# A change to a kernel

A Trainium2 kernel in Tile for eight cores. Each change is traced through the code before it is run; then its result is given, and at the end why.

## The inputs

From the reference program:

~~~python
kernel_name = 'mk_prb_d1_jaxref_r4_f2e13b'
~~~

The reference program's inputs, by name, type and shape, before any split over the cores:

~~~text
L0_attn_x: bfloat16 [16, 512, 256]
L0_attn_w_qkv: bfloat16 [768, 256]
L0_attn_w_out: bfloat16 [256, 256]
L0_ffn_wqkv: bfloat16 [2, 256, 1536]
L0_ffn_q_scale: bfloat16 [2, 64]
L0_ffn_k_scale: bfloat16 [2, 64]
L0_ffn_wo: bfloat16 [2, 512, 256]
L0_ffn_ln_g: bfloat16 [2, 256]
L0_ffn_ln_b: bfloat16 [2, 256]
L0_ffn_w1: bfloat16 [2, 256, 1364]
L0_ffn_b1: bfloat16 [2, 1364]
L0_ffn_w2: bfloat16 [2, 682, 256]
L0_ffn_b2: bfloat16 [2, 256]
~~~

## The kernel

This version passes the check below.

~~~python
import numpy as np
import ml_dtypes
import concourse.bass as bass
import concourse.tile as tile
from concourse import mybir
BF = mybir.dt.bfloat16
F32 = mybir.dt.float32
AF = mybir.ActivationFunctionType
OP = mybir.AluOpType
AX = mybir.AxisListType
CORES = ("core_a", "core_b", "hbm")
NS = 2
L = 512
NT = 4
HID = 682
SHIFT = 30.0
MASKED = -3.0e38
def input_shard_spec():
    return {"L0_attn_x": (CORES, None, None)}
def _bf(a):
    return np.ascontiguousarray(np.asarray(a, dtype=np.float32).astype(ml_dtypes.bfloat16))
def _consts():
    c = {}
    c["ident"] = _bf(np.eye(128))
    d = np.zeros((128, 128), np.float32)
    for b in range(4):
        for i in range(32):
            for j in range(32):
                if i % 16 == j % 16:
                    d[32 * b + i, 32 * b + j] = 1.0
    c["dup"] = _bf(d)
    e0 = np.zeros((128, 128), np.float32)
    e0[0, :] = 1.0
    c["row0"] = _bf(e0)
    c["cmask"] = _bf(np.tile(np.where(np.arange(128)[:, None] > np.arange(128)[None, :], -1e30, 0.0), (1, 2)))
    half = 8
    inv = 1.0 / 10000.0 ** (np.arange(half) / half)
    ang = np.arange(L)[:, None] * inv[None, :]
    cs = np.concatenate([np.cos(ang), np.cos(ang)], -1).T
    sn = np.concatenate([np.sin(ang), np.sin(ang)], -1).T
    blk = np.concatenate([cs, sn], 0)
    c["rope_a"] = _bf(np.tile(blk, (4, 1)))
    hi = np.arange(0, 64, 2, dtype=np.float64)
    inv = 1.0 / 10000.0 ** (hi / 64)
    t = np.arange(L, dtype=np.float64)
    fr = t[:, None] * inv[None, :]
    fr = np.concatenate([fr, fr], -1)
    base = (hi + 0.4 * 64) / (1.4 * 64)
    power = (t - L // 2) / 64.0
    sc = base[None, :] ** power[:, None]
    sc = np.concatenate([sc, sc], -1)
    sgn = np.concatenate([-np.ones(32), np.ones(32)])[None, :]
    tab = np.stack([np.stack([np.cos(fr) * sc, np.cos(fr) / sc], 1),
                    np.stack([sgn * np.sin(fr) * sc, sgn * np.sin(fr) / sc], 1)], 1)
    tab = tab.reshape(NT, 128, 2, 2, 64).transpose(1, 0, 2, 3, 4)
    c["xpos"] = np.ascontiguousarray(tab.astype(np.float32).reshape(128, NT * 256))
    return c
class Kern:
    def __init__(self, tc, ins, outs):
        self.tc, self.nc, self.ins, self.out = tc, tc.nc, ins, outs[0]
    def load(self, pool):
        nc, ins = self.nc, self.ins
        C = _consts()
        Q = [nc.sync, nc.scalar]
        def ext(name, shape, view, dt=BF, q=0, dst=None):
            t = pool.tile(shape, dt, name=name)
            Q[q].dma_start(out=t[:] if dst is None else dst(t), in_=view)
            return t
        def const(name, shape, dt, q):
            return ext(name, shape, nc.inline_tensor(C[name], name="c_" + name)[:, :], dt, q)
        self.x0 = pool.tile([128, NS, NT, 256], BF, name="x0")
        xv = ins["L0_attn_x"][:, :, :].rearrange("s (t p) c -> p s t c", p=128)
        self.lw = [{}, {}]
        def wqkv(l, q):
            self.lw[l]["wqkv"] = ext(f"wqkv{l}", [128, 2, 1536], ins["L0_ffn_wqkv"][l].rearrange("(c p) e -> p c e", p=128), q=q)
        def sc(l, q):
            t = pool.tile([128, 2, 64], BF, name=f"sc{l}")
            for i, n in enumerate(["L0_ffn_q_scale", "L0_ffn_k_scale"]):
                Q[q].dma_start(out=t[:, i, :], in_=ins[n][l:l + 1, :].partition_broadcast(128))
            self.lw[l]["sc"] = t
        def rest(l, q):
            w = self.lw[l]
            w["wo"] = ext(f"wo{l}", [128, 4, 256], ins["L0_ffn_wo"][l].rearrange("(c p) e -> p c e", p=128), q=q)
            r = pool.tile([18, 128], BF, name=f"vrow{l}")
            nc.vector.memset(r[:], 0.0)
            b1 = ins["L0_ffn_b1"]
            for a in range(2):
                o = a * HID
                Q[q].dma_start(out=r[a * 6:a * 6 + 5, :], in_=b1[l, o:o + 640].rearrange("(c p) -> c p", p=128))
                Q[q].dma_start(out=r[a * 6 + 5:a * 6 + 6, :42], in_=b1[l:l + 1, o + 640:o + 682])
            for i, n in enumerate(["L0_ffn_ln_g", "L0_ffn_ln_b", "L0_ffn_b2"]):
                Q[q].dma_start(out=r[12 + 2 * i:14 + 2 * i, :], in_=ins[n][l, :].rearrange("(c p) -> c p", p=128))
            w["vrow"] = r
            w["w1"] = pool.tile([128, 2, 2, HID], BF, name=f"w1{l}")
            for kc in range(2):
                Q[q].dma_start(out=w["w1"][:, kc],
                               in_=ins["L0_ffn_w1"][l][kc * 128:(kc + 1) * 128, :].rearrange("p (a e) -> p a e", a=2))
            w["w2"] = pool.tile([128, 6, 256], BF, name=f"w2{l}")
            Q[q].dma_start(out=w["w2"][:, 0:5, :], in_=ins["L0_ffn_w2"][l][0:640, :].rearrange("(c p) e -> p c e", p=128))
            Q[q].dma_start(out=w["w2"][:42, 5, :], in_=ins["L0_ffn_w2"][l][640:682, :])
        self.bias = {}
        for n, v in (("eps", 1e-5), ("rs", 0.5 * 30 * float(np.log(2.0))), ("sh", -SHIFT)):
            t = pool.tile([128, 1], F32, name="bias_" + n)
            nc.vector.memset(t[:], v)
            self.bias[n] = t
        nc.sync.dma_start(out=self.x0[:, 0], in_=xv[:, 0])
        self.ident = const("ident", [128, 128], BF, 1)
        nc.sync.dma_start(out=self.x0[:, 1], in_=xv[:, 1])
        wqkv(0, 0)
        self.wqkvn = ext("wqkvn", [128, 6, 256], ins["L0_attn_w_qkv"][:, :].rearrange("(c p) d -> p c d", p=128), q=1)
        sc(0, 0)
        self.xpos = const("xpos", [128, NT * 256], F32, 0)
        self.rope_a = const("rope_a", [128, L], BF, 1)
        self.dup = const("dup", [128, 128], BF, 1)
        self.cmask = const("cmask", [128, 256], BF, 0)
        rest(0, 0)
        sc(1, 0)
        wqkv(1, 0)
        self.woutn = ext("woutn", [128, 2, 256], ins["L0_attn_w_out"][:, :].rearrange("(c p) d -> p c d", p=128))
        self.row0 = const("row0", [128, 128], BF, 0)
        rest(1, 0)
        self.b2row = pool.tile([128, 256], BF, name="b2row")
        nc.gpsimd.memset(self.b2row[:], 0.0)
        nc.sync.dma_start(out=self.b2row[0:1, :], in_=ins["L0_ffn_b2"][1:2, :])
        self.rall = pool.tile([128, 2, 256], F32, name="rall")
        self.tab = [pool.tile([128, NT, 2, 2, 64], BF, name=f"tab{l}") for l in range(2)]
        self.wqk_a = pool.tile([128, 2, 32, 32], BF, name="wqk_a")
        self.wv_a = pool.tile([128, 2, 256], BF, name="wv_a")
        self.wout_a = pool.tile([128, 2, 256], BF, name="wout_a")
    def prep_attn(self, sm):
        nc = self.nc
        for dc in range(2):
            pt = sm.tile([128, 6, 128], BF, name="sm")
            for ec in range(6):
                nc.tensor.transpose(pt[:, ec, :], self.wqkvn[:, ec, dc * 128:(dc + 1) * 128], self.ident[:])
            qk = pt[:, 0:4, :].rearrange("p c (h d) -> p (c h) d", d=16)
            nc.vector.tensor_copy(self.wqk_a[:, dc, :, 0:16], qk)
            nc.vector.tensor_scalar_mul(self.wqk_a[:, dc, :, 16:24], qk[:, :, 8:16], -1.0)
            nc.vector.tensor_copy(self.wqk_a[:, dc, :, 24:32], qk[:, :, 0:8])
            nc.vector.tensor_copy(self.wv_a[:, dc, :], pt[:, 4:6, :].rearrange("p c e -> p (c e)"))
    def prep_out(self, sm):
        nc = self.nc
        pt = sm.tile([128, 2, 2, 128], BF, name="sm")
        for dc in range(2):
            for ec in range(2):
                nc.tensor.transpose(pt[:, dc, ec, :], self.woutn[:, ec, dc * 128:(dc + 1) * 128], self.ident[:])
        nc.vector.tensor_copy(self.wout_a[:], pt[:].rearrange("p a b c -> p a (b c)"))
    def prep_tab(self, l):
        nc, w, t = self.nc, self.lw[l], self.tab[l]
        xp = self.xpos[:].rearrange("p (t a b d) -> p t a b d", t=NT, a=2, b=2)
        for a in range(2):
            nc.gpsimd.tensor_tensor(t[:, :, 0, a, :], xp[:, :, 0, a, :],
                                    w["sc"][:, a:a + 1, :].to_broadcast([128, NT, 64]), OP.mult)
            for hf in range(2):
                nc.gpsimd.tensor_tensor(t[:, :, 1, a, hf * 32:hf * 32 + 32], xp[:, :, 1, a, hf * 32:hf * 32 + 32],
                                        w["sc"][:, a:a + 1, 32 - hf * 32:64 - hf * 32].to_broadcast([128, NT, 32]), OP.mult)
    def prep_vec(self, l, pool, sm):
        nc, w = self.nc, self.lw[l]
        pt = sm.tile([128, 18], BF, name="sm")
        nc.tensor.transpose(pt[:], w["vrow"][:], self.ident[:18, :18])
        w["vecf"] = pool.tile([128, 18], F32, name=f"vecf{l}")
        nc.vector.tensor_copy(w["vecf"][:], pt[:])
    def rstd(self, pool, var, n):
        nc = self.nc
        ln = pool.tile([128, n], F32, name="ln_" + str(n))
        r = pool.tile([128, n], F32, name="rstd_" + str(n))
        nc.scalar.activation(ln[:], var, AF.Ln, bias=self.bias["eps"][:])
        nc.scalar.activation(r[:], ln[:], AF.Exp, scale=-0.5)
        return r
    def body(self, safe, pers, work, big, sm, emit_out):
        nc, tc = self.nc, self.tc
        pre = "s" if safe else "f"
        xT = [[pers.tile([128, 2, 1 + L], BF, name=f"{pre}xT{l}{s}") for s in range(NS)] for l in range(2)]
        oT = [pers.tile([128, 4, 1 + L], BF, name=f"{pre}oT{s}") for s in range(NS)]
        v65 = [pers.tile([128, NT, 8, 65], BF, name=f"{pre}v65_{s}") for s in range(NS)]
        v17 = [pers.tile([128, NT, 16, 17], BF, name=f"{pre}v17_{s}") for s in range(NS)]
        aoT = [pers.tile([128, 2, L], BF, name=f"{pre}aoT{s}") for s in range(NS)]
        on_a = [pers.tile([128, NT, 256], BF, name=f"{pre}ona{s}") for s in range(NS)]
        for s in range(NS):
            for l in range(2):
                nc.gpsimd.memset(xT[l][s][:, :, 0:1], 0.0)
            nc.gpsimd.memset(oT[s][:, :, 0:1], 0.0)
            nc.gpsimd.memset(v65[s][:, :, :, 64:65], 1.0)
            nc.gpsimd.memset(v17[s][:, :, :, 16:17], 1.0)
        def ln0(s):
            mv = work.tile([128, NT, 2], F32, name="mv0")
            for t in range(NT):
                st = work.tile([128, 6], F32, name="bst0")
                nc.vector.bn_stats(st[:], self.x0[:, s, t, :])
                nc.vector.bn_aggr(mv[:, t, :], st[:])
            r = self.rstd(work, mv[:, :, 1], NT)
            for h in range(2):
                pt = sm.tile([128, 2, 2, 128], BF, name="sm")
                for t in (2 * h, 2 * h + 1):
                    xn = work.tile([128, 256], BF, name="xn")
                    nc.vector.tensor_scalar(xn[:], self.x0[:, s, t, :], mv[:, t, 0:1], r[:, t:t + 1], OP.subtract, OP.mult)
                    for c in range(2):
                        nc.tensor.transpose(pt[:, c, t - 2 * h, :], xn[:, c * 128:(c + 1) * 128], self.ident[:])
                nc.scalar.copy(xT[0][s][:, :, 1 + h * 256:257 + h * 256], pt[:].rearrange("p c a t -> p c (a t)"))
        def attn_v(s):
            x = xT[0][s]
            for t in range(NT):
                pv = sm.tile([128, 256], F32, name="sm")
                for c in range(2):
                    nc.tensor.matmul(pv[:], x[:, c, 1 + t * 128:129 + t * 128], self.wv_a[:, c, :], start=c == 0, stop=c == 1)
                nc.vector.tensor_copy(v17[s][:, t, :, 0:16], pv[:].rearrange("p (h d) -> p h d", d=16))
        def attn_pre(s, g):
            x = xT[0][s]
            hat = []
            for w in range(2):
                pq = sm.tile([128, L], F32, name="sm")
                for c in range(2):
                    wt = self.wqk_a[:, c, w * 16 + g * 4:w * 16 + g * 4 + 4, :].rearrange("p h d -> p (h d)")
                    nc.tensor.matmul(pq[:], wt, x[:, c, 1:1 + L], start=c == 0, stop=c == 1)
                hq = work.tile([128, L], BF, name=f"hat{w}")
                nc.vector.tensor_tensor(hq[:], pq[:], self.rope_a[:], OP.mult)
                hat.append(hq)
            pk = sm.tile([128, L], F32, name="sm")
            nc.tensor.matmul(pk[:], self.dup[:], hat[1][:], start=True, stop=True)
            kd = work.tile([128, L], BF, name="kd")
            nc.vector.tensor_copy(kd[:], pk[:])
            P = [work.tile([128, NT, 2, L], BF, name=f"Pa{p}") for p in range(2)]
            return s, g, hat[0], kd, P
        def attn_exp(G, i):
            s, g, qh, kd, P = G
            kt, p = i // 2, i % 2
            S = big.tile([128, 2, L], F32, name="big")
            if not safe:
                for r in range(2):
                    b = 64 * p + 32 * r
                    nc.tensor.matmul(S[:, r, :], kd[b:b + 32, kt * 128:(kt + 1) * 128], qh[b:b + 32, :],
                                     start=True, stop=True, tile_position=(b, 0))
                nc.scalar.activation(P[p][:, kt], S[:], AF.Exp, scale=0.25, bias=self.bias["sh"][:])
                return
            for r in range(2):
                b = 64 * p + 32 * r
                nc.tensor.matmul(S[:, r, :], qh[b:b + 32, kt * 128:(kt + 1) * 128], kd[b:b + 32, :],
                                 start=True, stop=True, tile_position=(b, 0))
            for r in range(2):
                m = work.tile([128, 1], F32, name="m_s")
                nc.vector.tensor_reduce(m[:], S[:, r, :], axis=AX.X, op=OP.max)
                nc.vector.tensor_scalar_mul(m[:], m[:], -0.25)
                E = work.tile([128, L], BF, name="E_s")
                nc.scalar.activation(E[:], S[:, r, :], AF.Exp, scale=0.25, bias=m[:])
                pt = sm.tile([128, NT, 128], BF, name="sm")
                for k2 in range(NT):
                    nc.tensor.transpose(pt[:, k2, :], E[:, k2 * 128:(k2 + 1) * 128], self.ident[:])
                nc.vector.tensor_copy(P[p][:, :, r, kt * 128:(kt + 1) * 128], pt[:])
        def attn_post(G):
            s, g, _, _, P = G
            po = sm.tile([128, NT, 4, 17], F32, name="sm")
            for p in range(2):
                for r in range(2):
                    h = g * 4 + p * 2 + r
                    for qt in range(NT):
                        for kt in range(NT):
                            nc.tensor.matmul(po[:, qt, p * 2 + r, :], P[p][:, kt, r, qt * 128:(qt + 1) * 128],
                                             v17[s][:, kt, h, :], start=kt == 0, stop=kt == NT - 1)
            ra = self.rall[:, s, g * 16:g * 16 + 16].rearrange("p (q h) -> p q h", q=NT)
            nc.vector.reciprocal(ra, po[:, :, :, 16])
            nc.vector.tensor_tensor(on_a[s][:, :, g * 64:g * 64 + 64].rearrange("p q (h d) -> p q h d", d=16),
                                    po[:, :, :, 0:16], ra.unsqueeze(3).to_broadcast([128, NT, 4, 16]), OP.mult)
            if g == 3:
                attn_fin(s)
        def attn_fin(s):
            for t in range(NT):
                pt = sm.tile([128, 2, 128], BF, name="sm")
                for c in range(2):
                    nc.tensor.transpose(pt[:, c, :], on_a[s][:, t, c * 128:(c + 1) * 128], self.ident[:])
                nc.vector.tensor_copy(aoT[s][:, :, t * 128:(t + 1) * 128], pt[:])
        qkT = [pers.tile([128, 8, L], BF, name=f"{pre}qkT{s}") for s in range(NS)]
        hnT = [pers.tile([128, 2, L], BF, name=f"{pre}hnT{s}") for s in range(NS)]
        def s1q(l, s, t, d):
            w, x = self.lw[l], xT[l][s]
            d["xs"] = xs = [x[:, 0, 1 + t * 128:129 + t * 128], x[:, 1, t * 128:128 + t * 128]]
            d["sq"] = work.tile([128, 16, 64], BF, name="sq")
            d["pq"] = []
            d["ss"] = work.tile([128, 16], F32, name="ss")
            for a in range(2):
                pq = sm.tile([128, 8, 64], F32, name="sm")
                for c in range(2):
                    nc.tensor.matmul(pq[:].rearrange("p h d -> p (h d)"), xs[c], w["wqkv"][:, c, a * 512:(a + 1) * 512], start=c == 0, stop=c == 1)
                nc.scalar.activation(d["sq"][:, a * 8:a * 8 + 8, :], pq[:], AF.Square)
                d["pq"].append(pq)
            half = work.tile([128, 16, 32], BF, name="half")
            nc.gpsimd.tensor_tensor(half[:], d["sq"][:, :, 0:32], d["sq"][:, :, 32:64], OP.add)
            nc.vector.tensor_reduce(d["ss"][:], half[:], axis=AX.X, op=OP.add)
            nc.vector.tensor_scalar_max(d["ss"][:], d["ss"][:], 1e-24)
        def s1v(l, s, t, d):
            w, xs = self.lw[l], d["xs"]
            pv = sm.tile([128, 512], F32, name="sm")
            for c in range(2):
                nc.tensor.matmul(pv[:], xs[c], w["wqkv"][:, c, 1024:1536], start=c == 0, stop=c == 1)
            nc.scalar.copy(v65[s][:, t, :, 0:64], pv[:].rearrange("p (h d) -> p h d", d=64))
        def s1b(l, s, t, d):
            lg = work.tile([128, 16], F32, name="lg")
            nc.scalar.activation(lg[:], d["ss"][:], AF.Ln, scale=float(2.0 ** 30))
            rn = work.tile([128, 16], F32, name="rn")
            nc.scalar.activation(rn[:], lg[:], AF.Exp, scale=-0.5, bias=self.bias["rs"][:])
            qn = work.tile([128, 16, 64], BF, name="qn")
            for a in range(2):
                nc.vector.tensor_tensor(qn[:, a * 8:a * 8 + 8, :], d["pq"][a][:],
                                        rn[:, a * 8:a * 8 + 8].unsqueeze(2).to_broadcast([128, 8, 64]), OP.mult)
            A = work.tile([128, 2, 8, 64], BF, name="ropeA", bufs=1)
            B = work.tile([128, 2, 8, 64], BF, name="ropeB", bufs=1)
            q4 = qn[:].rearrange("p (a h) d -> p a h d", a=2)
            tb = self.tab[l]
            nc.vector.tensor_tensor(A[:], q4, tb[:, t, 0].unsqueeze(2).to_broadcast([128, 2, 8, 64]), OP.mult)
            for hf in range(2):
                nc.vector.tensor_tensor(B[:, :, :, hf * 32:hf * 32 + 32], q4[:, :, :, 32 - hf * 32:64 - hf * 32],
                                        tb[:, t, 1, :, hf * 32:hf * 32 + 32].unsqueeze(2).to_broadcast([128, 2, 8, 32]), OP.mult)
            R = work.tile([128, 1024], BF, name="ropeR")
            nc.gpsimd.tensor_tensor(R[:], A[:].rearrange("p a h d -> p (a h d)"), B[:].rearrange("p a h d -> p (a h d)"), OP.add)
            d["R"] = R
        def s2a(l, s, t, d):
            R = d["R"]
            pt = sm.tile([128, 8, 128], BF, name="sm")
            for c in range(8):
                nc.tensor.transpose(pt[:, c, :], R[:, c * 128:(c + 1) * 128], self.ident[:])
            nc.vector.tensor_copy(qkT[s][:, :, t * 128:(t + 1) * 128], pt[:])
            d["ron"] = work.tile([128, 8, 64], BF, name="ron")
            d["P"] = []
        def s2b(l, s, t, d, m):
            T = qkT[s]
            wins = [t - 1, t] if t > 0 else [t]
            nw = len(wins)
            P = work.tile([128, 2, 2, 2, 128], BF, name=f"Pl{m}")
            if not safe:
                S = big.tile([128, 2, 2, 2, 128], F32, name="big")
                for r in range(2):
                    nc.tensor.matmul(S[:, r, :, nw - 1, :], self.ident[:], self.cmask[:, 0:256].rearrange("p (a b) -> p a b", a=2),
                                     start=True, stop=False, skip_group_check=True)
                for c2 in range(2):
                    c = 2 * m + c2
                    for wi, kw in enumerate(wins):
                        for r in range(2):
                            b = 64 * r
                            nc.tensor.matmul(S[:, r, c2, wi, :], T[b:b + 64, 4 + c, kw * 128:(kw + 1) * 128],
                                             T[b:b + 64, c, t * 128:(t + 1) * 128], start=False, stop=True, tile_position=(b, 0),
                                             skip_group_check=True)
                nc.scalar.activation(P[:, :, :, 0:nw, :], S[:, :, :, 0:nw, :], AF.Exp, scale=8.0)
                if nw == 2:
                    v = P[:, :, :, 0, :]
                    nc.gpsimd.affine_select(v, v, pattern=[[0, 2], [0, 2], [-1, 128]], compare_op=OP.is_ge, fill=0.0,
                                            base=0, channel_multiplier=1)
            else:
                for c2 in range(2):
                    c = 2 * m + c2
                    for r in range(2):
                        b = 64 * r
                        S = sm.tile([128, 2, 128], F32, name="sm")
                        for wi, kw in enumerate(wins):
                            nc.tensor.matmul(S[:, wi, :], T[b:b + 64, c, t * 128:(t + 1) * 128],
                                             T[b:b + 64, 4 + c, kw * 128:(kw + 1) * 128], start=True, stop=True, tile_position=(b, 0))
                        Z = work.tile([128, 2, 128], F32, name="Z_s")
                        nc.vector.tensor_scalar_mul(Z[:, 0:nw, :], S[:, 0:nw, :], 8.0)
                        for wi, kw in enumerate(wins):
                            sg = 1 if kw == t else -1
                            nc.gpsimd.affine_select(Z[:, wi, :], Z[:, wi, :], pattern=[[-sg, 128]], compare_op=OP.is_ge,
                                                    fill=MASKED, base=0, channel_multiplier=sg)
                        mx = work.tile([128, 1], F32, name="m_s")
                        nc.vector.tensor_reduce(mx[:], Z[:, 0:nw, :], axis=AX.XY, op=OP.max)
                        nc.vector.tensor_scalar_sub(Z[:, 0:nw, :], Z[:, 0:nw, :], mx[:])
                        nc.vector.tensor_scalar_max(Z[:, 0:nw, :], Z[:, 0:nw, :], -1e4)
                        E = work.tile([128, 2, 128], BF, name="E2_s")
                        nc.scalar.activation(E[:, 0:nw, :], Z[:, 0:nw, :], AF.Exp)
                        pt = sm.tile([128, 2, 128], BF, name="sm")
                        for wi in range(nw):
                            nc.tensor.transpose(pt[:, wi, :], E[:, wi, :], self.ident[:])
                        nc.vector.tensor_copy(P[:, r, c2, 0:nw, :], pt[:, 0:nw, :])
            d["P"].append(P)
        def s3a(l, s, t, d):
            wins = [t - 1, t] if t > 0 else [t]
            nw = len(wins)
            ron = d["ron"]
            for m in range(2):
                P = d["P"][m]
                po = sm.tile([128, 4, 65], F32, name="sm")
                for c2 in range(2):
                    for r in range(2):
                        j = c2 * 2 + r
                        for wi, kw in enumerate(wins):
                            nc.tensor.matmul(po[:, j, :], P[:, r, c2, wi, :], v65[s][:, kw, m * 4 + j, :],
                                             start=wi == 0, stop=wi == nw - 1)
                o = 64 + (l * NT + t) * 8 + m * 4
                rr = self.rall[:, s, o:o + 4]
                nc.vector.reciprocal(rr, po[:, :, 64])
                nc.vector.tensor_tensor(ron[:, m * 4:m * 4 + 4, :], po[:, :, 0:64],
                                        rr.unsqueeze(2).to_broadcast([128, 4, 64]), OP.mult)
        def s3b(l, s, t, d):
            ron = d["ron"]
            pt = sm.tile([128, 4, 128], BF, name="sm")
            for c in range(4):
                nc.tensor.transpose(pt[:, c, :], ron[:, 2 * c:2 * c + 2, :].rearrange("p h d -> p (h d)"), self.ident[:])
            nc.scalar.copy(oT[s][:, :, 1 + t * 128:129 + t * 128], pt[:])
        def s4a(l, s, t, d):
            w, x = self.lw[l], xT[l][s]
            ph = sm.tile([128, 256], F32, name="sm")
            for hf in range(2):
                a = t * 128 + 1 - hf
                cs = slice(hf * 128, hf * 128 + 128)
                for c in range(4):
                    nc.tensor.matmul(ph[:, cs], oT[s][:, c, a:a + 128], w["wo"][:, c, cs], start=c == 0, stop=False)
                nc.tensor.matmul(ph[:, cs], x[:, hf, a:a + 128], self.ident[:], start=False, stop=True)
            st = work.tile([128, 6], F32, name="bst")
            nc.vector.bn_stats(st[:], ph[:])
            mv = work.tile([128, 2], F32, name="mv")
            nc.vector.bn_aggr(mv[:], st[:])
            d["ph"], d["mv"] = ph, mv
        def s4b(l, s, t, d):
            w, ph, mv = self.lw[l], d["ph"], d["mv"]
            r = self.rstd(work, mv[:, 1:2], 1)
            hn = work.tile([128, 256], BF, name="hn")
            nc.vector.tensor_scalar(hn[:], ph[:], mv[:, 0:1], r[:], OP.subtract, OP.mult)
            pt = sm.tile([128, 2, 128], BF, name="sm")
            for c in range(2):
                nc.tensor.transpose(pt[:, c, :], hn[:, c * 128:(c + 1) * 128], self.ident[:])
            for c in range(2):
                nc.vector.tensor_scalar(hnT[s][:, c, t * 128:(t + 1) * 128], pt[:, c, :], w["vecf"][:, 12 + c:13 + c],
                                        w["vecf"][:, 14 + c:15 + c], OP.mult, OP.add)
        glu = [pers.tile([128, 6, L], BF, name=f"{pre}glu{s}") for s in range(NS)]
        HP = [128, 128, 128, 128, 128, HID - 640]
        def ffn1(l, s, j):
            w, n = self.lw[l], HP[j]
            pa = [sm.tile([128, L], F32, name="sm") for _ in range(2)]
            for a in (1, 0):
                for c in range(2):
                    nc.tensor.matmul(pa[a][:n, :], w["w1"][:, c, a, j * 128:j * 128 + n], hnT[s][:, c, :],
                                     start=c == 0, stop=c == 1)
            ge = work.tile([128, L], BF, name="ge")
            nc.scalar.activation(ge[:n, :], pa[1][:n, :], AF.Gelu, bias=w["vecf"][:n, 6 + j:7 + j])
            nc.vector.scalar_tensor_tensor(glu[s][:n, j, :], pa[0][:n, :], w["vecf"][:n, j:j + 1], ge[:n, :], OP.add, OP.mult)
        def ffn2_mid(l, s):
            w, x = self.lw[l], xT[l][s]
            for c in range(2):
                cs = slice(c * 128, c * 128 + 128)
                px = sm.tile([128, L], F32, name="sm")
                nc.tensor.matmul(px[:], self.ident[:], x[:, c, 1:1 + L], start=True, stop=False)
                for k in range(4):
                    nc.tensor.matmul(px[:], w["wo"][:, k, cs], oT[s][:, k, 1:1 + L], start=False, stop=False)
                for j in range(6):
                    nc.tensor.matmul(px[:], w["w2"][:HP[j], j, cs], glu[s][:HP[j], j, :], start=False, stop=j == 5)
                nc.vector.tensor_scalar_add(xT[l + 1][s][:, c, 1:1 + L], px[:], w["vecf"][:, 16 + c:17 + c])
        def ffn2_out(l, s, t, ob):
            w, x = self.lw[l], xT[l][s]
            ts = slice(t * 128, t * 128 + 128)
            ts1 = slice(1 + t * 128, 129 + t * 128)
            px = sm.tile([128, 256], F32, name="sm")
            nc.tensor.matmul(px[:], self.ident[:], self.x0[:, s, t, :], start=True, stop=False)
            nc.tensor.matmul(px[:], self.row0[:], self.b2row[:], start=False, stop=False)
            for c in range(2):
                nc.tensor.matmul(px[:], aoT[s][:, c, ts], self.wout_a[:, c, :], start=False, stop=False)
                nc.tensor.matmul(px[:, c * 128:c * 128 + 128], x[:, c, ts1], self.ident[:], start=False, stop=False)
            for k in range(4):
                nc.tensor.matmul(px[:], oT[s][:, k, ts1], w["wo"][:, k, :], start=False, stop=False)
            for j in range(6):
                nc.tensor.matmul(px[:], glu[s][:HP[j], j, ts], w["w2"][:HP[j], j, :], start=False, stop=j == 5)
            nc.vector.tensor_copy(ob[:, t, :], px[:])
        groups = [(s, g) for s in range(NS) for g in range(4)]
        live = {}
        def fill():
            n = 0
            live[0] = attn_pre(*groups[0])
            for gi in range(len(groups)):
                for i in range(8):
                    yield
                    attn_exp(live[gi], i)
                    if i == 1 and gi:
                        attn_post(live[gi - 1])
                    if i == 3 and gi + 1 < len(groups):
                        live[gi + 1] = attn_pre(*groups[gi + 1])
            yield
            attn_post(live[len(groups) - 1])
        f = fill()
        def F(n=1):
            for _ in range(n):
                next(f, None)
        jobs = [(l, s, t, {}) for l in range(2) for s in range(NS) for t in range(NT)]
        n = len(jobs)
        per = {7: 3, 11: 3, 15: 3, 16: 3}
        with tc.manual_schedule(engines={mybir.EngineType.Activation}):
            ln0(0)
            if not safe:
                self.prep_tab(0)
            for i in range(n + 4):
                A, B, C, D = [jobs[i - k] if 0 <= i - k < n else None for k in range(4)]
                done = jobs[i - 4] if i >= 4 and jobs[i - 4][2] == NT - 1 else None
                k = per.get(i, 4)
                if A:
                    s1q(*A)
                if C:
                    s3a(*C)
                if D:
                    s4a(*D)
                if i == 0:
                    s1v(*A)
                    if not safe:
                        self.prep_attn(sm)
                if done:
                    for j in range(3):
                        ffn1(done[0], done[1], j)
                else:
                    F()
                if B:
                    s2a(*B)
                if done:
                    for j in range(3, 6):
                        ffn1(done[0], done[1], j)
                    nc.scalar.preload_act_table_set("natural_log_exp_and_others")
                if A:
                    s1b(*A)
                if D:
                    s4b(*D)
                if i == 0:
                    attn_v(0)
                F()
                if A and i:
                    s1v(*A)
                if C:
                    s3b(*C)
                if B:
                    s2b(*B, 0)
                F()
                if B:
                    s2b(*B, 1)
                if k == 4:
                    F()
                if done:
                    if done[0] == 0:
                        ffn2_mid(done[0], done[1])
                    else:
                        ob = work.tile([128, NT, 256], BF, name="ob")
                        for t in range(NT):
                            ffn2_out(1, done[1], t, ob)
                        emit_out(done[1], ob)
                if i == 1:
                    ln0(1)
                if i == 2 and not safe:
                    self.prep_vec(0, pers, sm)
                if i == 3:
                    attn_v(1)
                if i == 4 and not safe:
                    self.prep_tab(1)
                    self.prep_out(sm)
                    self.prep_vec(1, pers, sm)
                if i == n + 2:
                    for _ in f:
                        pass
def kernel(tc, ins, outs):
    nc = tc.nc
    out = outs[0]
    k = Kern(tc, ins, outs)
    with tc.sbuf_pool(name="const", bufs=1) as cp, tc.sbuf_pool(name="pers", bufs=1) as pers, \
            tc.sbuf_pool(name="work", bufs=2) as work, \
            tc.psum_pool(name="big", bufs=2) as big, tc.psum_pool(name="sm", bufs=4) as sm:
        nc.scalar.preload_act_table_set("natural_log_exp_and_others")
        k.load(cp)
        ov = out[:, :, :].rearrange("(r s) (t p) c -> s p r t c", s=NS, p=128)
        def emit_out(s, ob):
            every = nc.dram_tensor(f"every{s}", [128, 8, NT, 256], BF)
            every = every[:, :, :, :]
            with tc.collective(replica_groups=[list(range(8))], shared_outs=[every], sems=1) as cc:
                (recv,) = cc.sems
                cc.remote_dma_broadcast_einops(every.rearrange("p r t c -> p r (t c)"), ob[:].rearrange("p t c -> p (t c)"),
                                               remote_sem=recv, repeat="R p f -> S p R f")
                cc.wait_inc(recv, 16, acquire=[every])
            for r in range(8):
                nc.sync.dma_start(out=ov[s][:, r], in_=every[:, r])
        k.body(False, pers, work, big, sm, emit_out)
~~~

## The check

Each version is built for the chip and then run in the instruction-level simulator with its race detector on. The run must end, and the outputs must be finite and agree with the reference within bounds. A version can fail by a data race, a semaphore race, a deadlock, NaN or inf, wrong values, a read of memory that it has not written, or a refusal by the build. The simulator fills memory that was never written with NaN and refuses most reads of bytes that still belong to an earlier tile. Tile gives a tile its slot at its first write; tiles of one tag take their slots in the order in which the code first writes them, while other ready work may be reordered; a deadlock over slots is found when the kernel is built.

## Change 1, to the kernel above

~~~diff
--- before.py
+++ after.py
@@ -270,48 +270,55 @@
                 nc.vector.tensor_copy(aoT[s][:, :, t * 128:(t + 1) * 128], pt[:])
         qkT = [pers.tile([128, 8, L], BF, name=f"{pre}qkT{s}") for s in range(NS)]
         hnT = [pers.tile([128, 2, L], BF, name=f"{pre}hnT{s}") for s in range(NS)]
-        def s1q(l, s, t, d):
+        def p0(l, s, t, d):
             w, x = self.lw[l], xT[l][s]
-            d["xs"] = xs = [x[:, 0, 1 + t * 128:129 + t * 128], x[:, 1, t * 128:128 + t * 128]]
-            d["sq"] = work.tile([128, 16, 64], BF, name="sq")
-            d["pq"] = []
-            d["ss"] = work.tile([128, 16], F32, name="ss")
+            xs = [x[:, 0, 1 + t * 128:129 + t * 128], x[:, 1, t * 128:128 + t * 128]]
+            d["pp"] = []
+            for a in range(3):
+                pq = sm.tile([128, 512], F32, name="sm")
+                for c in range(2):
+                    nc.tensor.matmul(pq[:], xs[c], w["wqkv"][:, c, a * 512:(a + 1) * 512], start=c == 0, stop=c == 1)
+                d["pp"].append(pq)
+        def p1(l, s, t, d):
+            d["qk"] = work.tile([128, 16, 64], BF, name="qk")
             for a in range(2):
-                pq = sm.tile([128, 8, 64], F32, name="sm")
-                for c in range(2):
-                    nc.tensor.matmul(pq[:].rearrange("p h d -> p (h d)"), xs[c], w["wqkv"][:, c, a * 512:(a + 1) * 512], start=c == 0, stop=c == 1)
-                nc.scalar.activation(d["sq"][:, a * 8:a * 8 + 8, :], pq[:], AF.Square)
-                d["pq"].append(pq)
+                nc.scalar.copy(d["qk"][:, a * 8:a * 8 + 8, :], d["pp"][a][:].rearrange("p (h d) -> p h d", d=64))
+            nc.scalar.copy(v65[s][:, t, :, 0:64], d["pp"][2][:].rearrange("p (h d) -> p h d", d=64))
+        def p2(l, s, t, d):
+            qk = d["qk"]
+            sq = work.tile([128, 16, 64], BF, name="sq", bufs=1)
+            nc.gpsimd.tensor_tensor(sq[:], qk[:], qk[:], OP.mult)
             half = work.tile([128, 16, 32], BF, name="half")
-            nc.gpsimd.tensor_tensor(half[:], d["sq"][:, :, 0:32], d["sq"][:, :, 32:64], OP.add)
-            nc.vector.tensor_reduce(d["ss"][:], half[:], axis=AX.X, op=OP.add)
-            nc.vector.tensor_scalar_max(d["ss"][:], d["ss"][:], 1e-24)
-        def s1v(l, s, t, d):
-            w, xs = self.lw[l], d["xs"]
-            pv = sm.tile([128, 512], F32, name="sm")
-            for c in range(2):
-                nc.tensor.matmul(pv[:], xs[c], w["wqkv"][:, c, 1024:1536], start=c == 0, stop=c == 1)
-            nc.scalar.copy(v65[s][:, t, :, 0:64], pv[:].rearrange("p (h d) -> p h d", d=64))
-        def s1b(l, s, t, d):
-            lg = work.tile([128, 16], F32, name="lg")
-            nc.scalar.activation(lg[:], d["ss"][:], AF.Ln, scale=float(2.0 ** 30))
-            rn = work.tile([128, 16], F32, name="rn")
-            nc.scalar.activation(rn[:], lg[:], AF.Exp, scale=-0.5, bias=self.bias["rs"][:])
-            qn = work.tile([128, 16, 64], BF, name="qn")
-            for a in range(2):
-                nc.vector.tensor_tensor(qn[:, a * 8:a * 8 + 8, :], d["pq"][a][:],
-                                        rn[:, a * 8:a * 8 + 8].unsqueeze(2).to_broadcast([128, 8, 64]), OP.mult)
+            nc.gpsimd.tensor_tensor(half[:], sq[:, :, 0:32], sq[:, :, 32:64], OP.add)
+            d["half"] = half
             A = work.tile([128, 2, 8, 64], BF, name="ropeA", bufs=1)
             B = work.tile([128, 2, 8, 64], BF, name="ropeB", bufs=1)
-            q4 = qn[:].rearrange("p (a h) d -> p a h d", a=2)
+            q4 = qk[:].rearrange("p (a h) d -> p a h d", a=2)
             tb = self.tab[l]
             nc.vector.tensor_tensor(A[:], q4, tb[:, t, 0].unsqueeze(2).to_broadcast([128, 2, 8, 64]), OP.mult)
             for hf in range(2):
                 nc.vector.tensor_tensor(B[:, :, :, hf * 32:hf * 32 + 32], q4[:, :, :, 32 - hf * 32:64 - hf * 32],
                                         tb[:, t, 1, :, hf * 32:hf * 32 + 32].unsqueeze(2).to_broadcast([128, 2, 8, 32]), OP.mult)
+            d["AB"] = A, B
+        def p3a(l, s, t, d):
+            A, B = d["AB"]
             R = work.tile([128, 1024], BF, name="ropeR")
             nc.gpsimd.tensor_tensor(R[:], A[:].rearrange("p a h d -> p (a h d)"), B[:].rearrange("p a h d -> p (a h d)"), OP.add)
-            d["R"] = R
+            d["R0"] = R
+        def p3b(l, s, t, d):
+            ss = work.tile([128, 16], F32, name="ss")
+            nc.vector.tensor_reduce(ss[:], d["half"][:], axis=AX.X, op=OP.add)
+            nc.vector.tensor_scalar_max(ss[:], ss[:], 1e-24)
+            lg = work.tile([128, 16], F32, name="lg")
+            nc.scalar.activation(lg[:], ss[:], AF.Ln, scale=float(2.0 ** 30))
+            rn = work.tile([128, 16], F32, name="rn")
+            nc.scalar.activation(rn[:], lg[:], AF.Exp, scale=-0.5, bias=self.bias["rs"][:])
+            d["rn"] = rn
+        def p4(l, s, t, d):
+            Q = work.tile([128, 1024], BF, name="qn")
+            nc.vector.tensor_tensor(Q[:].rearrange("p (h d) -> p h d", d=64), d["R0"][:].rearrange("p (h d) -> p h d", d=64),
+                                    d["rn"][:].unsqueeze(2).to_broadcast([128, 16, 64]), OP.mult)
+            d["R"] = Q
         def s2a(l, s, t, d):
             R = d["R"]
             pt = sm.tile([128, 8, 128], BF, name="sm")
@@ -407,11 +414,14 @@
             mv = work.tile([128, 2], F32, name="mv")
             nc.vector.bn_aggr(mv[:], st[:])
             d["ph"], d["mv"] = ph, mv
-        def s4b(l, s, t, d):
-            w, ph, mv = self.lw[l], d["ph"], d["mv"]
+        def p11(l, s, t, d):
+            ph, mv = d["ph"], d["mv"]
             r = self.rstd(work, mv[:, 1:2], 1)
             hn = work.tile([128, 256], BF, name="hn")
             nc.vector.tensor_scalar(hn[:], ph[:], mv[:, 0:1], r[:], OP.subtract, OP.mult)
+            d["hn"] = hn
+        def p12(l, s, t, d):
+            w, hn = self.lw[l], d["hn"]
             pt = sm.tile([128, 2, 128], BF, name="sm")
             for c in range(2):
                 nc.tensor.transpose(pt[:, c, :], hn[:, c * 128:(c + 1) * 128], self.ident[:])
@@ -477,62 +487,47 @@
                 next(f, None)
         jobs = [(l, s, t, {}) for l in range(2) for s in range(NS) for t in range(NT)]
         n = len(jobs)
-        per = {7: 3, 11: 3, 15: 3, 16: 3}
-        with tc.manual_schedule(engines={mybir.EngineType.Activation}):
+        E = mybir.EngineType
+        with tc.manual_schedule(engines={E.Activation, E.PE, E.DVE, E.Pool}):
             ln0(0)
             if not safe:
                 self.prep_tab(0)
-            for i in range(n + 4):
-                A, B, C, D = [jobs[i - k] if 0 <= i - k < n else None for k in range(4)]
-                done = jobs[i - 4] if i >= 4 and jobs[i - 4][2] == NT - 1 else None
-                k = per.get(i, 4)
-                if A:
-                    s1q(*A)
-                if C:
-                    s3a(*C)
-                if D:
-                    s4a(*D)
+            for i in range(n + 5):
+                T = [jobs[i - k] if 0 <= i - k < n else None for k in range(5)]
+                def go(fn, k, *x):
+                    if T[k]:
+                        fn(*T[k], *x)
+                done = T[4] if T[4] and T[4][2] == NT - 1 else None
+                go(p3a, 1)
+                go(s3b, 3)
+                F()
+                go(p12, 4)
+                go(s2b, 2, 0)
+                go(p0, 0)
+                go(p3b, 1)
+                F()
+                go(s2b, 2, 1)
+                go(s4a, 3)
+                go(p1, 0)
+                if i == 0 and not safe:
+                    self.prep_attn(sm)
+                go(p4, 1)
                 if i == 0:
-                    s1v(*A)
-                    if not safe:
-                        self.prep_attn(sm)
+                    attn_v(0)
+                if not done:
+                    F()
+                go(p11, 3)
+                go(s3a, 2)
+                go(s2a, 1)
+                go(p2, 0)
                 if done:
-                    for j in range(3):
+                    for j in range(6):
                         ffn1(done[0], done[1], j)
+                    nc.scalar.preload_act_table_set("natural_log_exp_and_others")
+                    if done[0] == 0:
+                        ffn2_mid(done[0], done[1])
                 else:
                     F()
-                if B:
-                    s2a(*B)
-                if done:
-                    for j in range(3, 6):
-                        ffn1(done[0], done[1], j)
-                    nc.scalar.preload_act_table_set("natural_log_exp_and_others")
-                if A:
-                    s1b(*A)
-                if D:
-                    s4b(*D)
-                if i == 0:
-                    attn_v(0)
-                F()
-                if A and i:
-                    s1v(*A)
-                if C:
-                    s3b(*C)
-                if B:
-                    s2b(*B, 0)
-                F()
-                if B:
-                    s2b(*B, 1)
-                if k == 4:
-                    F()
-                if done:
-                    if done[0] == 0:
-                        ffn2_mid(done[0], done[1])
-                    else:
-                        ob = work.tile([128, NT, 256], BF, name="ob")
-                        for t in range(NT):
-                            ffn2_out(1, done[1], t, ob)
-                        emit_out(done[1], ob)
                 if i == 1:
                     ln0(1)
                 if i == 2 and not safe:
@@ -543,9 +538,14 @@
                     self.prep_tab(1)
                     self.prep_out(sm)
                     self.prep_vec(1, pers, sm)
-                if i == n + 2:
+                if i == n + 1:
                     for _ in f:
                         pass
+        for s in range(NS):
+            ob = work.tile([128, NT, 256], BF, name="ob")
+            for t in range(NT):
+                ffn2_out(1, s, t, ob)
+            emit_out(s, ob)
 def kernel(tc, ins, outs):
     nc = tc.nc
     out = outs[0]
~~~

### Trace

1. The diff, hunk by hunk.
- Hunk 1: `s1q`, `s1v`, `s1b` become `p0` (three `sm` PSUM tiles [128,512] F32), `p1` (ScalarE copies into new tag `qk` and into `v65`), `p2` (`sq` with bufs=1, `half`, `ropeA`, `ropeB`), `p3a` (`ropeR`), `p3b` (`ss`, `lg`, `rn`), `p4` (tag `qn`, stored as `d["R"]`).
- Hunk 2: `s4b` splits into `p11` (`rstd`, `hn`) and `p12` (transposes through `sm`, writes `hnT`).
- Hunk 3: `manual_schedule` now covers Activation, PE, DVE and Pool. The loop has `n + 5` = 21 trips and five stages `T[0..4]`, in a new call order. `done` is `T[4]`.
- Hunk 4: the drain of `f` moves to `i == n + 1` = 17. `ffn2_out` and `emit_out` move after the loop.

2. Operand legality. `nc.gpsimd.tensor_tensor(sq[:], qk[:], qk[:], OP.mult)` has SBUF operands only. The `p1` copies read PSUM on ScalarE. Each `p0` output is 512 fp32, one bank. In `p4` both inputs are SBUF from partition 0. SBUF grows by `qk` (2 × 2 KiB) and shrinks by one `sq` slot (2 KiB). Rope is linear within a head, so scaling by `rn` after it gives the same value up to rounding. Every operand is legal.

3. Stage order for job j, which is `T[k]` on trip j+k.
- Trip j: `p0`, `p1`, `p2`.
- Trip j+1: `p3a`, `p3b`, `p4`, `s2a`.
- Trip j+2: `s2b` 0 and 1, then `s3a`.
- Trip j+3: `s3b`, `s4a`, `p11`.
- Trip j+4: `p12`, then `ffn1` if t = 3.

Each `d[...]` key is set before its use. `vecf` of layer 0 is written at i = 2 and first read at trip 4. `prep_attn` and `attn_v(0)`: the first `F()` at i = 0 runs `attn_pre(*groups[0])`, which reads `wqk_a`.

4. Who writes `wqk_a` before that read? `fill()` begins `live[0] = attn_pre(*groups[0])` and only then reaches `yield`, so the first `next(f)` emits `attn_pre(0, 0)`. In the old order `prep_attn(sm)` stood before the first `F()`. In the new order trip 0 runs `go(p3a, 1)` and `go(s3b, 3)` (both empty, `T[1]` and `T[3]` are None), then `F()`. `self.prep_attn(sm)` comes after `go(p1, 0)`, two `F()` calls later. So `nc.tensor.matmul(pq[:], wt, x[:, c, 1:1 + L], ...)`, with `wt` a view of `self.wqk_a`, is written before `nc.vector.tensor_copy(self.wqk_a[:, dc, :, 0:16], qk)`. `load` only allocates `wqk_a = pool.tile(...)`; nothing there writes it. Dependencies follow code order, so this read precedes the write and the write waits on it. Group (0, 0) reads `wqk_a` heads 0..3 and 16..19 unwritten, on every schedule. If the read is let through, NaN goes into `hat`, `kd`, then `P` by the second `F()` (`attn_exp(live[0], 0)`), then `on_a[0]` columns 0..63 and the output.

5. The tile takes its slot at its first write, and here a read comes first. How the builder treats a read of a tile without a slot is not printed; the printed lines show an unwritten read at trip 0.

6. Layer 1 input. Jobs 0-3 are (0,0,t), 4-7 are (0,1,t), 8-11 are (1,0,t), 12-15 are (1,1,t). `done` for job 3 falls at i = 7, and `ffn2_mid` writes `xT[1][0]` at the end of that trip. `p0` of job 8 reads it at i = 8. Job 7 is done at i = 11, and job 12 starts at i = 12. Both reads follow their writes.

7. Shared per-sequence buffers across layers. `v65[0]` tile 0 is rewritten at i = 8; the last layer-0 reader of `v65[0]` is `s3a` of job 3 at i = 5. `qkT[0]` is rewritten from i = 9, last read at i = 5. `oT[0]` is rewritten from i = 11, after `ffn2_mid` at i = 7. `hnT[0]`: `p12` of job 3 precedes `ffn1` within trip 7. No stale read arises here.

8. PSUM `sm` slots, four, with four engines now held to code order. Could a new tile wait on a reader written later? Middle trip: `s3b` pt, `F()` (up to three tiles in `attn_pre`, each read at once), `p12` pt, then `p0` takes three tiles whose readers are in `p1`. Between `p0` and `p1` stand `F()`, `s2b` (pool `big`) and `s4a`, whose `ph` is held until `p11`. Three `pp` plus `ph` make four, and `p1` releases three without needing a slot.

The second `F()` may allocate too. Count calls: four per ordinary trip. Call 1 is `attn_pre` only; call c from 2 to 65 runs `attn_exp` number c−2. `attn_post` comes at i-index 1, c = 8g+3; `attn_pre` at index 3, c = 8g+5. On trips 0-6 the second call is c = 4i+2, even, so no `sm` use. Done trips make two calls: trip 7 uses 29 and 30, trip 8 uses 31-34, with second calls 30 and 32; parity is kept, and second calls stay even throughout. After `p1`, `ph` holds one slot while the third `F()` cycles through the other three. `ffn1` holds two at a time. No cycle over `sm` follows from a free pool of slots.

9. SBUF tags. `ropeA`/`ropeB` (bufs=1) are written in `p2` at the end of trip j and read by `p3a` at the start of j+1, ahead of the next `p2`. `hn` from `p11` is read by `p12` on the next trip before the next `p11`. `ron` is allocated in `s2a` (j+1), first written in `s3a` (j+2), read in `s3b` (j+3): two slots suffice. `half` is read by `p3b` before the next `p2`. `Pa` tiles: `attn_pre` of g+1 follows `attn_post` of g−1. All close.

10. Remaining reads. `v17[0]` is written at i = 0; the first `attn_post` is call 11. `xT[0][1]` comes from `ln0(1)` at i = 1; job 4 reads it at i = 4, and group 4's `attn_pre` is call 29. `tab[1]` is written at i = 4 and read at i = 8. The drain at i = 17 finishes `attn_fin(1)` before the trailing `ffn2_out`, which has `glu` from i = 15 and 19. The collective now sits outside `manual_schedule`, with two `ob` slots for two sequences.

11. Weighing. One fault is certain on every schedule and is met on trip 0: `attn_pre(0, 0)` reads `wqk_a` before `prep_attn` writes it. The slot counts in steps 8 and 9 show no deadlock that would be found earlier at build. The forecast is a failure by a read of never-written memory; NaN from the fill value, or a refusal by the build, are the lesser possibilities.

Verdict before the run: it reads memory that it has not written, or goes out of bounds (chance of passing: 3 in 100).

### Result

The version read memory that it had not written, or went out of bounds.

~~~text
concourse.bass_interp.WorkerFailure: Worker process crashed during simulation: 1 (exit code 1), 2 (exit code 1), 3 (exit code 1), 4 (exit code 1), 5 (exit code 1), 7 (exit code 1), 8 (exit code 1)
Worker 1 raised RuntimeError: Attempt to read data for sbuf tensor wqk_a_185 (id: 34) accessed memory that's uninitialized
(The other workers' errors are in this exception's `raised`, and on stderr.)
~~~

## Trying a fix

Step 4 found this fault. Worker 1's uninitialized SBUF tensor `wqk_a_185` (id: 34) is the `wqk_a` read by trip 0's first `F()`. The repair must put `prep_attn` before that call; beside `prep_tab(0)`, ahead of the loop, it keeps the new stage order.

~~~diff
--- before.py
+++ after.py
@@ -493,4 +493,5 @@
             if not safe:
                 self.prep_tab(0)
+                self.prep_attn(sm)
             for i in range(n + 5):
                 T = [jobs[i - k] if 0 <= i - k < n else None for k in range(5)]
@@ -510,6 +511,4 @@
                 go(s4a, 3)
                 go(p1, 0)
-                if i == 0 and not safe:
-                    self.prep_attn(sm)
                 go(p4, 1)
                 if i == 0:
~~~

All of `wqk_a` and `wv_a` is written before `attn_pre(0, 0)` and `attn_v(0)`. `prep_attn` holds one `sm` tile at a time while no other is live, and adds no SBUF. The later peak stays at four `sm` tiles: three `pp` and `ph`, since the second `F()` of each trip is an even call without `sm`. Rounding through the bf16 `qk`, or a fault the crash hid, remains the risk. Chance of passing: 90 in 100.

The patched version passed the check.

The pass confirms that writing `wqk_a` ahead of the loop is enough, and that no second fault stood behind this one. It was not run on a chip. The patch cures the fault. It gives up a little of the new order: on trip 0 the PE's `p0` now stands behind the transposes of `wqkvn`. Inside trip 0, just before its first `F()`, would likely serve as well, though no run tested that place.

## Why change 1 failed

The rule comes from the code: a tile's writer must stand before its first reader, and `load` only allocates `wqk_a`. In the original kernel, `self.prep_attn(sm)` stood ahead of the first `F()`, which protected the read.

A chip would be harmed too (not run). The Trainium skill, "TensorE: Matmul & The Clock Gate", states that matmuls run in program order and that a transpose is a matmul. With PE under `manual_schedule`, likely in code order, the read would come before the transposes that feed `wqk_a`. Heads 0..3 of sequence 0 would use leftover SBUF bytes as weights.

The trace in hindsight. Step 4 decided it. One clause of step 10 is false: the drain at i = 17 does not run `attn_fin(1)`. Trips 0 to 17 make 66 calls (15 × 4 + 3 × 2), and call 66, the last `F()` of trip 17, already runs the final `attn_post` and `attn_fin(1)`, so the drain finds nothing left. `attn_fin(1)` still precedes the trailing `ffn2_out`.

The result settles step 5's doubt and step 11's alternatives: the build accepted the read of the unwritten tile, and the simulator stopped at the read rather than passing NaN on. The patched version's pass also bears out steps 8 and 9, since neither the build nor the run met a slot deadlock.

To carry over. When a schedule loop that advances a generator is reordered, run the first trip by hand. Include the code ahead of the generator's first `yield`, and check that one-time preparation such as `prep_attn` still stands before the first call that reads its tiles.
